# A change to a kernel

A Trainium2 kernel in raw Bass. Each change is traced through the code before it is run; then its result is given, and at the end why.

## The inputs

From the reference program:

~~~python
kernel_name = 'mk_adj_ffn_d1_adj_r2_e188a3'
~~~

The reference program's inputs, by name, type and shape:

~~~text
x: float32 [3327, 128]
adj: float32 [3327, 3327]
L0_gnn_gat_W: float32 [3, 128, 128]
L0_gnn_gat_a: float32 [3, 256, 1]
L0_gnn_edge_Wih: float32 [384, 128]
L0_gnn_edge_Whh: float32 [384, 128]
L0_gnn_edge_bih: float32 [384]
L0_gnn_edge_bhh: float32 [384]
L0_gnn_node_Wih: float32 [384, 128]
L0_gnn_node_Whh: float32 [384, 128]
L0_gnn_node_bih: float32 [384]
L0_gnn_node_bhh: float32 [384]
L0_ffn_gamma: float32 [128]
L0_ffn_beta: float32 [128]
L0_ffn_Wr: float32 [128, 8]
L0_ffn_br: float32 [8]
L0_ffn_W1: float32 [8, 128, 256]
L0_ffn_b1: float32 [8, 256]
L0_ffn_W2: float32 [8, 256, 128]
L0_ffn_b2: float32 [8, 128]
~~~

## The kernel

This version passes the check below. Parts that the changes do not touch are left out, as marked.

~~~python
from contextlib import ExitStack
import concourse.bass as bass
from concourse import mybir
import numpy as np
N = 3327
H = 128
HEADS = 3
TILES = -(-N // 128)
# ... lines 9 to 15 stand in the diff
SLOTS = 4
ALPHA = 0.2
NEG_INF = -9e15
LOWEST = -3e38
EPS = 1e-5
# ... lines 21 to 24 left out
BLOCKS = NP // BLOCK
SCORES = 2 * HEADS
STAT = 3
UW = 32
HE = H + SCORES + HEADS
GROWS = STAT * E
# ... lines 31 to 43 stand in the diff
            pick_expert[E * q + e, e, :] = 1.0
    iota = np.tile(np.arange(-E, 0, dtype=np.float32), (128, 1))
    return ident, sum_parts, pick_score, pick_expert, iota
class InOrder:
    def __init__(self, engine, semaphore):
        self.engine, self.semaphore, self.value = engine, semaphore, 0
    def done(self, instruction):
        instruction.then_inc(self.semaphore, 1)
        self.value = self.value + 1
        self.engine.wait_ge(self.semaphore, self.value)
GRU = {
    "pe": ["edge gates", "edge candidate", "heads", "node"],
# ... lines 56 to 65 left out
def tiles_by_four(engine, first, end, body):
    rounds = (end - first) // SLOTS
    with engine.Fori(0, rounds) as p:
        for k in range(SLOTS):
            body(SLOTS * p + (first + k), k)
    for t in range(first + rounds * SLOTS, end):
        body(t, t % SLOTS)
class Steps:
    def __init__(self, engine, who, g, own=None):
        self.engine, self.who, self.g, self.own = engine, who, g, own
        self.signals, self.chain = [], 0
    def after(self, semaphore, who, name, back=0):
# ... lines 78 to 85 left out
    def end(self):
        assert self.signals == GRU[self.who], self.signals
        assert self.own is None or self.chain == GRU["settled"], self.chain
def graph_layer_kernel(nc, x, x_t, adj_rows, adj_cols, diag, ident_in, sum_parts_in, pick_score_in,
# ... lines 90 to 95 left out
    AX = mybir.AxisListType
    ctx = ExitStack()
    with ctx:
        def sb(name, shape, dt=f32):
            return ctx.enter_context(nc.sbuf_tensor(name, shape, dt))
        def sem(name):
            return ctx.enter_context(nc.semaphore(name))
        psum = ctx.enter_context(nc.psum_tensor("psum", [128, 8 * 512], f32))
        bank = [psum[:, b * 512:(b + 1) * 512] for b in range(8)]
        h = sb("h", [128, TILES, HE])
        h_t = sb("h_t", [128, NP])
        support = sb("support", [128, NP])
        big = sb("big", [128, TILES * CHUNK])
# ... lines 109 to 116 stand in the diff
        off_diag = sb("off_diag", [128, 128])
        zero_bf = sb("zero_bf", [128, 512], bf16)
        bn = sb("bn", [128, TILES, 6])
        stats = sb("stats", [128, 6, TILES])
        neg_max = sb("neg_max", [128, HEADS, TILES])
        denom = sb("denom", [128, HEADS, TILES])
        inv_denom = sb("inv_denom", [128, HEADS, TILES])
# ... lines 124 to 130 stand in the diff
        minus_count = sb("minus_count", [1, len(CHUNKS)])
        flag_f = sb("flag_f", [1, 1])
        flag = sb("flag", [1, 1], i32)
        pick_score = node_w[0:32, :, :].rearrange("p k f -> p (k f)").rearrange("p (r c) -> p r c", r=SCORES)
        h_feat = h[:, :, 0:H]
        x_nodes = support[:, :].rearrange("p (t f) -> p t f", f=H)
        gat_wt_sb = heads[:, 1, 0:HEADS * H].rearrange("p (i f) -> p i f", i=HEADS)
        NU = TILES * SCORES
        u_all = heads[:, 2, 0:NU].rearrange("p (t i s) -> p t i s", i=HEADS, s=2)
# ... lines 140 to 158 stand in the diff
            views, at = [], 0
            for width in widths:
                views.append(buffer[:, at:at + width])
                at += width
            assert at <= buffer.shape[-1], (at, buffer.shape)
            return views
        (x_feat, xn, w1_f, w2_f) = carve(
            big[:, 0:RING * CHUNK + 2 * HEADS * CHUNK], [NP, NP, E * HID, E * HID])
        (wih_n, whh_n) = (node_w[:, k, :] for k in range(2))
        (wih_e, whh_e) = carve(big[:, (RING + 2 * HEADS) * CHUNK:], [3 * H] * 2)
# ... lines 169 to 191 left out
        gparts = gparts_f.rearrange("p (t q e) -> p t q e", q=STAT, e=E)
        first, second, where, gap, w_first, w_second = (small_f[:, k * TILES:(k + 1) * TILES] for k in range(6))
        act_f = work[:, 4096:4096 + 4 * BLOCK]
        act_h = act_f.rearrange("p (b a n) -> p b a n", b=2, a=HALVES)
        prod_h = heads[:, 0, 0:4 * BLOCK].rearrange("p (b a n) -> p b a n", b=2, a=HALVES)
        y_sb = heads[:, 1, 0:2 * BLOCK].rearrange("p (b n) -> p b n", b=2)
        x_in = [sem("x_in0"), sem("x_in1")]
        small_in, gatw_in, consts = sem("small_in"), sem("gatw_in"), sem("consts")
        dve_order, pool_order = sem("dve_order"), sem("pool_order")
        h_ready, ht_psum, ht_ready = sem("h_ready"), sem("ht_psum"), sem("ht_ready")
# ... lines 202 to 228 stand in the diff
        dense_in = sem("dense_in")
        by_pe, by_act, by_dve, dense_order = sem("by_pe"), sem("by_act"), sem("by_dve"), sem("dense_order")
        n_turned, n_normed, n_back, n_input = (sem(f"n_{n}") for n in ("turned", "normed", "back", "input"))
        l_psum, l_gap, l_weights, l_parts, l_turned, l_gates, l_rows = (
            sem(f"l_{n}") for n in ("psum", "gap", "weights", "parts", "turned", "gates", "rows"))
        m_hid, m_gate, m_act, m_prod, m_used, m_out = (
            sem(f"m_{n}") for n in ("hid", "gate", "act", "prod", "used", "out"))
        m_stored = [sem("m_stored0"), sem("m_stored1")]
        dve_waits, pool_waits = sem("dve_waits"), sem("pool_waits")
        NCH = len(CHUNKS)
        EARLY_LOADS = 12
        parities = range(2)
        GROUPS = [(q, range(4 * q, min(4 * q + 4, TILES))) for q in range(-(-TILES // 4))]
        def stretches(c):
            for third, (t0, t1) in enumerate(THIRDS):
                yield t0, t0 + SLOT, (3 * c + third) % 2 * SLOT
            yield THIRDS[2][0] + SLOT, TILES, 2 * SLOT
        block = ctx.enter_context(nc.Block())
        @block.sync
        def _(sp):
            for k, (t0, t1) in enumerate(((0, 8), (8, TILES))):
                sp.dma_start(x_nodes[:, t0:t1, :], x[t0 * 128:t1 * 128, :].rearrange("(t p) f -> p t f", p=128))\
                    .then_inc(x_in[k], 16)
            for dst, src in ((ident[:, :], ident_in), (sum_parts[:, :], sum_parts_in),
                             (pick_score[:, :, :], pick_score_in)):
                sp.dma_start(dst, src).then_inc(small_in, 16)
            sp.dma_start(gat_wt_sb, gat_w_t.rearrange("i p f -> p i f")).then_inc(gatw_in, 16)
            for i in range(HEADS):
# ... lines 257 to 265 stand in the diff
                c0, w = CHUNKS[c]
                t0, t1 = THIRDS[third]
                n = 3 * c + third
                if n >= 2:
                    sp.wait_ge(used, TILES * ((n - 2) // 3) + THIRDS[(n - 2) % 3][1] + credit)
                for a, b, at in ((t0, t0 + SLOT, n % 2 * SLOT), (t0 + SLOT, t1, 2 * SLOT)):
# ... lines 272 to 280 stand in the diff
            signed = sp.value_load(flag[0:1, 0:1])
            sp.wait_ge(c_psum, NCH)
# ... lines 283 to 293 stand in the diff
                    if head > 0:
                        sp.wait_ge(r_max["signed"], TILES * head)
                    for s in parities:
                        sp.dma_start(rowbuf[:, s, :], scores_dram[HEADS * s + head].partition_broadcast(128))\
                            .then_inc(q_ready, 16)
                    with sp.Fori(0, TILES) as t:
                        sp.wait_ge(r_free_signed, TILES * head + t + 1)
                        sp.dma_start(row[0], adj_rows[bass.ds(t * 128, 128), :]).then_inc(r_in_signed, 16)
            with sp.Else():
                for t in range(TILES):
                    if t >= ROWS:
# ... lines 305 to 313 stand in the diff
                (b1_sb, b1.rearrange("e (a p) -> p e a", p=128)), (iota, iota_in),
                (wih_n, node_wih_t), (whh_n, node_whh_t),
                (b2_sb[0:E, :], b2), (b2_sb[E:2 * E, :], b2), (b2_sb[2 * E:3 * E, :], b2))
            assert len(early) == EARLY_LOADS
            for k, src in enumerate((edge_bih, edge_bhh, node_bih, node_bhh)):
# ... lines 319 to 323 left out
            def to_all(k, i0, out, first, end):
                return sp.dma_start(out[:, :, first:end],
                                    stats_dram[i0:i0 + HEADS, first:end].partition_broadcast(128)).then_inc(k, 16)
            sp.wait_ge(k_rows, 1)
            sp.dma_start(stats_dram[0:HEADS, :].rearrange("i (t p) -> (i t) p", p=128), by_row[:, 0, :])\
                .then_inc(k_stored, 16)
            for c, (c0, w) in enumerate(CHUNKS):
                for third, (t0, t1) in enumerate(THIRDS):
                    n = 3 * c + third
                    if n == 1:
                        sp.wait_ge(k_stored, 16)
                        to_all(k_in[0], 0, rowbuf, 0, CHUNK)
                        sp.wait_ge(k_rows, 2)
                        sp.dma_start(stats_dram[HEADS:2 * HEADS, :].rearrange("i (t p) -> (i t) p", p=128),
                                     by_row[:, 1, :]).then_inc(d_stored, 16)
# ... lines 339 to 345 stand in the diff
                    load_third(c, third, ring, g_w, SLOTS, g_in)
            sp.wait_ge(g_w, TILES * NCH + SLOTS)
            for dst, src in ((x_feat, x_t), (diag_bc, diag.partition_broadcast(128))):
                sp.dma_start(dst, src).then_inc(late_in, 16)
            sp.wait_ge(g_mm, TILES * NCH + FREE)
# ... lines 351 to 353 left out
            with sp.Fori(0, BLOCKS // 2) as g:
                for b in parities:
                    sp.wait_ge(m_out, 2 * g + b + 1 + FREE)
                    sp.dma_start(out_t[:, bass.ds((2 * g + b) * BLOCK, BLOCK)], y_sb[:, b, :])\
# ... lines 358 to 361 left out
        def _(pool):
            order = InOrder(pool, pool_order)
            nc.gpsimd.memset(zero_bf[:, :], 0.0).then_inc(consts, 1)
            order.done(nc.gpsimd.memset(off_diag[:, :], 1.0))
            nc.gpsimd.affine_select(out=off_diag[:, :], in_=off_diag[:, :], compare_op=ALU.not_equal,
                                    fill=0.0, base=0, pattern=[[-1, 128]], channel_multiplier=1)\
                .then_inc(consts, 1)
            def clear_diagonal(c, t, tile):
                c0, w = CHUNKS[c]
                if c0 <= t * 128 < c0 + w:
                    crossed = tile[:, t * 128 - c0:t * 128 - c0 + 128]
# ... lines 373 to 409 stand in the diff
        def _(act):
            def root(k):
                act.wait_ge(var_ready, k + 1)
                nc.scalar.activation(stats[:, 1, :], stats[:, 0, :], ACT.Sqrt).then_inc(root_ready, 1)
            def load_table(function):
                nc.scalar.activation(table_out[:, :], zero_bf[:, 0:1], function)
            root(0)
            for q in range(-(-TILES // 4)):
                n = min(4, TILES - 4 * q) * 128
# ... lines 419 to 442 stand in the diff
            def denominators_plain():
                nc.scalar.nop().then_inc(r_exp["plain"], HEADS + 1)
                load_table(ACT.Exp)
                with act.Fori(0, TILES // 2) as p:
                    for b in parities:
                        for i in range(HEADS):
                            k, n = (HEADS * b + i) % 2, HEADS * b + i
                            act.wait_ge(r_max["plain"], 2 * HEADS * p + (ROWS * HEADS + n + 1))
                            nc.scalar.activation(masked[k], masked[k], ACT.Exp, bias=row_min[:, b, i:i + 1],
                                                 scale=-1.0, accum_out=denom[:, i, bass.ds(2 * p + b, 1)])\
                                .then_inc(r_exp["plain"], 1)
                        nc.scalar.activation(neg_max[:, :, bass.ds(2 * p + b, 1)].squeeze(2), row_min[:, b, :],
                                             ACT.Copy).then_inc(r_exp["plain"], 1)
                act.wait_ge(r_exp["plain"], (HEADS + 1) * (TILES + 1))
            def denominators_signed():
                nc.scalar.nop().then_inc(r_exp["signed"], FREE)
                for head in range(HEADS):
                    with act.Fori(0, TILES // 2) as p:
                        for b in parities:
                            act.wait_ge(r_max["signed"], 2 * p + (TILES * head + b + 1))
                            nc.scalar.activation(masked[b], masked[b], ACT.Exp,
                                                 bias=neg_max[:, head, bass.ds(2 * p + b, 1)],
                                                 accum_out=denom[:, head, bass.ds(2 * p + b, 1)])\
                                .then_inc(r_exp["signed"], 1)
                act.wait_ge(r_exp["signed"], HEADS * TILES + FREE)
            with act.If(signed > 0):
                denominators_signed()
            with act.Else():
                denominators_plain()
            nc.scalar.nop().then_inc(rows_done, 1)
# ... lines 473 to 484 stand in the diff
                    if v == "signed":
                        with act.Fori(0, TILES) as t:
                            act.wait_ge(g_y, t + (TILES * c + 1))
                            place = wexp[:, 0:2, :, 0:w].rearrange("p b i c -> p (b i) c")
                            nc.scalar.activation(place, place, ACT.Exp, scale=-1.0).then_inc(g_e, 1)
                        continue
                    def tile(t, k):
                        n = TILES * c
                        slot = (n + k) % SLOTS
                        place = wexp[:, slot, LAST, 0:w]
                        act.wait_ge(g_w, t + (n + 1))
                        nc.scalar.activation(place, rowbuf[:, LAST, c0:c0 + w], ACT.Relu,
                                             bias=h[:, bass.ds(t, 1), H + SCORES + LAST]).then_inc(g_relu, 1)
# ... lines 498 to 500 left out
                        act.wait_ge(g_relu, t + (n + 1))
                        nc.scalar.activation(place, place, ACT.Exp, scale=-1.0).then_inc(g_e, 1)
# ... lines 503 to 511 left out
            nc.scalar.nop().then_inc(by_act, START)
# ... lines 513 to 535 left out
            for q, tiles in GROUPS:
                w = len(tiles) * 128
                act.wait_ge(n_back, q + 1)
                nc.scalar.activation(xn[:, q * 512:q * 512 + w], bank[q][:, 0:w], ACT.Identity, bias=beta_sb,
                                     scale=gamma_sb).then_inc(n_input, 1)
            act.wait_ge(l_gap, 1)
            nc.scalar.activation(w_first, gap, ACT.Sigmoid)
            nc.scalar.activation(w_second, gap, ACT.Sigmoid, scale=-1.0).then_inc(l_weights, 1)
# ... lines 544 to 559 left out
        def _(dve):
            order = InOrder(dve, dve_order)
# ... lines 562 to 598 left out
            nc.vector.memset(u_parts[:, :, :], 0.0).then_inc(u_clear, 1)
            normalise(lambda t: x_nodes[:, t, :], h_feat, h_ready, lambda q: dve.wait_ge(x_in[q >= 2], 16))
            dve.wait_ge(v_psum, 1)
            nc.vector.tensor_copy(w_att[:, :], bank[2][:, 0:SCORES]).then_inc(v_ready, 1)
            dve.wait_ge(u_clear, 1)
            order.done(nc.vector.memset(u_parts[:, :, UW:UW + 1], 1.0))
            dve.wait_ge(u_psum, 1)
            order.done(nc.vector.tensor_copy(heads[:, 2, 0:NU], bank[3][:, 0:NU]))
            for q in range(STAT):
                order.done(nc.vector.tensor_copy(u_part, u_all))
                for s in range(2):
                    for m in range(2):
                        at = UW * m + 1 + SCORES * q + HEADS * s
                        nc.vector.tensor_copy(u_parts[:, :, at:at + HEADS], u_part[:, :, :, s ^ m])
                order.done(nc.vector.tensor_copy(u_f32, u_part))
# ... lines 614 to 647 stand in the diff
            def maxima_plain():
                step = r_order["plain"]
                nc.vector.nop().then_inc(r_max["plain"], ROWS * HEADS)
                EACH = 6
                def clear_row(p, j):
                    b, turn = j % ROWS, j // ROWS
                    dve.wait_ge(r_in[b], 32 * p + 16 * (turn + 1))
                    crossed = row[b][:, bass.ds((EACH * p + j) * 128, 128)]
                    nc.vector.tensor_tensor(crossed, crossed, off_diag[:, :], ALU.mult).then_inc(step, 1)
                def mask_row(p, j):
                    b = j % ROWS
                    dve.wait_ge(step, 2 * EACH * p + (2 * j + 1))
                    nc.vector.tensor_scalar(row[b], row[b], 0.0, -NEG_INF, ALU.is_le, ALU.mult).then_inc(step, 1)
                def take(p, j, last=False):
                    ahead = (p, j + 1) if j < EACH - 1 else (p + 1, 0)
                    dve.wait_ge(step, 2 * EACH * p + (2 * j + 2))
                    for i in range(HEADS):
                        dve.wait_ge(r_exp["plain"], (HEADS + 1) * EACH * p + ((HEADS + 1) * j + (2, 3, 5)[i]))
                        apart(dve, dve_waits)
                        nc.vector.tensor_tensor_reduce(
                            out=masked[(HEADS * j + i) % 2], in0=row[j % ROWS], in1=rowbuf[:, i, :], scale=1.0,
                            scalar=-LOWEST, op0=ALU.add, op1=ALU.min, accum_out=row_min[:, j % 2, i:i + 1])\
                            .then_inc(r_max["plain"], 1)
# ... lines 671 to 675 left out
                dve.wait_ge(b_ready, HEADS * NCH)
# ... lines 677 to 681 left out
            def maxima_signed():
                scores_by_node()
                step = r_order["signed"]
                nc.vector.nop().then_inc(r_free_signed, 1)
# ... lines 686 to 729 left out
            nc.vector.reciprocal(inv_denom[:, :, :], inv_denom[:, :, :]).then_inc(k_ready, 1)
# ... lines 731 to 734 left out
            def keep(c):
                c0, w = CHUNKS[c]
                dve.wait_ge(g_mm, TILES * (c + 1) + FREE)
# ... lines 738 to 742 left out
            def products_signed():
                nc.vector.nop().then_inc(g_w, SLOTS)
                for c, (c0, w) in enumerate(CHUNKS):
                    if c < 2:
                        dve.wait_ge(k_in[c], 16)
                    for first, end, at in stretches(c):
                        dve.wait_ge(g_clear, 3 * c + min(first // SLOT, 2) + 1)
                        with dve.Fori(0, end - first) as p:
# ... lines 751 to 758 left out
                            dve.wait_ge(g_mm, p + (n + 2))
# ... lines 760 to 764 left out
                            last.then_inc(g_order_dve, 1)
                            dve.wait_ge(g_order_dve, p + (n + 1))
                            nc.vector.tensor_tensor(wadj[:, 0, :, 0:w], wadj[:, 0, :, 0:w],
                                                    wadj[:, 1, :, 0:w], ALU.add).then_inc(g_w, 1)
                    keep(c)
            def products_plain():
                nc.vector.nop().then_inc(g_w, SLOTS)
                def distance(c, t, k):
                    c0, w = CHUNKS[c]
                    n = TILES * c
                    dve.wait_ge(g_w, t + (n + 1))
# ... lines 776 to 779 left out
                def product(c, t, k, place):
                    c0, w = CHUNKS[c]
                    n = TILES * c
                    dve.wait_ge(g_e, t + (n + 1))
                    dve.wait_ge(g_mm, t + (n + 1))
                    nc.vector.tensor_tensor(wadj[:, k % 2, :, 0:w], wexp[:, (n + k) % SLOTS, :, 0:w],
                                            ring[:, bass.ds(place, 1), 0:w].broadcast_to([128, HEADS, w]),
                                            ALU.mult).then_inc(g_w, 1)
                dve.wait_ge(k_in[0], 16)
                distance(0, 0, 0)
                for c in range(NCH):
                    for first, end, at in stretches(c):
                        if c > 0 and first == SLOT:
                            keep(c - 1)
                        dve.wait_ge(g_clear, 3 * c + min(first // SLOT, 2) + 1)
# ... lines 795 to 813 left out
            nc.vector.nop().then_inc(by_dve, START)
            nc.vector.nop().then_inc(dense_order, START)
# ... lines 816 to 863 left out
            nc.vector.tensor_tensor(gap, first, second, ALU.subtract).then_inc(l_gap, 1)
# ... lines 865 to 873 left out
            nc.vector.nop().then_inc(l_parts, 1)
            for q, tiles in GROUPS:
                w = len(tiles) * 128
                dve.wait_ge(l_gates, q + 1)
                nc.vector.tensor_copy(gates_t[0:GROWS, q * 512:q * 512 + w],
                                      gates_bf[0:GROWS, q * 512:q * 512 + w])\
                    .then_inc(l_rows, 1 if q < len(GROUPS) - 1 else BLOCKS - q)
            nc.vector.nop().then_inc(m_prod, FREE)
            nc.vector.nop().then_inc(m_out, FREE)
            for b in parities:
                nc.vector.nop().then_inc(m_stored[b], 16)
            with dve.Fori(0, BLOCKS // 2) as gg:
                for gb in parities:
# ... lines 887 to 895 left out
                    dve.wait_ge(m_used, 2 * E * gg + (E * (gb + 1) + FREE))
# ... lines 897 to 901 left out
        def _(pe):
            pe.wait_ge(small_in, 48)
            pe.wait_ge(consts, 2)
# ... lines 905 to 909 left out
            for q in range(len(GROUPS) + 1):
                if q < len(GROUPS):
                    pe.wait_ge(h_ready, q + 1)
                    if q >= 2:
                        pe.wait_ge(ht_ready, q - 1)
                    for t in GROUPS[q][1]:
                        last = nc.tensor.transpose(bank[q % 2][:, t % 4 * 128:(t % 4 + 1) * 128], h[:, t, 0:H],
                                                   ident[:, :])
                    last.then_inc(ht_psum, 1)
                if q == 1:
                    pe.wait_ge(v_ready, 1)
                if q >= 1:
                    pe.wait_ge(ht_ready, q)
                    for t in GROUPS[q - 1][1]:
# ... lines 924 to 1001 stand in the diff
                    if c >= 2:
                        pe.wait_ge(g_kept, HEADS * (c - 1))
# ... lines 1004 to 1022 stand in the diff
                sum_heads("plain")
            nc.tensor.nop().then_inc(by_pe, START)
            pe.wait_ge(g_kept, HEADS * (NCH - 1))
            pe.wait_ge(early_in, 16 * (EARLY_LOADS + 2))
            with pe.Fori(0, BLOCKS // 2) as gg:
                for b in parities:
                    here = bass.ds((2 * gg + b) * BLOCK, BLOCK)
                    at = Steps(pe, "pe", 2 * gg + b)
                    attention = gru_tmp[:, b, 0, :]
                    def both(out, gru, a, inp):
                        wih, whh = gru_w[gru]
                        nc.tensor.matmul(out[:, 0:BLOCK], wih[:, a * H:(a + 1) * H], inp, start=True, stop=False)
# ... lines 1035 to 1045 left out
                    pe.wait_ge(g_kept, HEADS * NCH)
# ... lines 1047 to 1085 left out
            nc.tensor.nop().then_inc(m_used, FREE)
# ... lines 1087 to 1099 left out
            def down(gg, n):
# ... lines 1101 to 1106 left out
                pe.wait_ge(m_prod, 2 * E * gg + (n + 1 + FREE))
# ... lines 1108 to 1122 left out
def kernel(**inputs):
# ... lines 1124 to 1132 left out
    ident, sum_parts, pick_score, pick_expert, iota = host_constants()
# ... lines 1134 to 1157 left out
~~~

## The check

Each version is built for the chip and then run in the instruction-level simulator with its race detector on. The run must end, and the outputs must be finite and agree with the reference within bounds. A version can fail by a data race, a semaphore race, a deadlock, NaN or inf, wrong values, a read of memory that it has not written, or a refusal by the build. The simulator fills memory that was never written with NaN and refuses most reads of bytes that still belong to an earlier tile. The race detector takes semaphore waits and drains, with what follows from them, as order. Queue order serves between TensorE's matmuls and transposes, except in the row-tile case below; on another engine it does not order a compute instruction's write after an earlier compute instruction's read, whatever the distance. It also counts as data races, when nothing orders them, two engines on one PSUM bank and 32-partition quadrant, reads included; two matmuls from different row tiles of one tiling mode into one bank and quadrant; and two Pool instructions in which different Q7 cores both read or both write the same 16 partitions, the cores being counted from each operand's start partition. A wait on an engine's compute instruction covers its earlier compute instructions. Most reads of SBUF or PSUM bytes last written under another tensor's name are refused, padding included.

## Change 1, to the kernel above

~~~diff
--- before.py
+++ after.py
@@ -9,7 +9,8 @@
 NP = TILES * 128
 CHUNK = 512
 CHUNKS = [(c, min(CHUNK, NP - c)) for c in range(0, NP, CHUNK)]
-PARTS = ((0, 12), (12, TILES))
+QUADS = [(t, min(t + 4, TILES)) for t in range(0, TILES, 4)]
+NQ = len(QUADS)
 THIRDS = ((0, 8), (8, 16), (16, TILES))
 SLOT = 8
 ROWS = 3
@@ -31,13 +32,15 @@
 FREE = 2
 def host_constants():
     ident = np.eye(128, dtype=np.float32)
-    sum_parts = np.zeros((32, 32), np.float32)
-    for q in range(STAT):
-        for r in range(SCORES):
-            sum_parts[1 + SCORES * q + r, r] = 1.0
+    sum_parts = np.zeros((128, 32), np.float32)
+    for j in range(4):
+        sum_parts[UW * j, 0] = 1.0
+        for q in range(STAT):
+            for r in range(SCORES):
+                sum_parts[UW * j + 1 + SCORES * q + r, 1 + r] = 1.0
     pick_score = np.zeros((32, SCORES, 128), np.float32)
     for r in range(SCORES):
-        pick_score[r, r, :] = -1.0
+        pick_score[1 + r, r, :] = -1.0
     pick_expert = np.zeros((32, E, 128), np.float32)
     for q in range(STAT):
         for e in range(E):
@@ -109,8 +112,6 @@
         rowbuf = sb("rowbuf", [128, HEADS, NP])
         heads = sb("heads", [128, HEADS, NP])
         work = sb("work", [128, 12 * CHUNK])
-        h_tile = sb("h_tile", [128, 2, H])
-        u_tile = sb("u_tile", [128, SLOTS, 2 * UW], bf16)
         node_w = sb("node_w", [128, 2, 3 * H])
         u_parts = sb("u_parts", [128, TILES, 2 * UW], bf16)
         ident = sb("ident", [128, 128])
@@ -124,7 +125,7 @@
         row_max = sb("row_max", [128, 3])
         table_out = sb("table_out", [128, 1])
         by_row = sb("by_row", [HEADS * TILES, 2, 128])
-        sum_parts = sb("sum_parts", [32, 32])
+        sum_parts = sb("sum_parts", [128, 32])
         att_vec = sb("att_vec", [128, HEADS, 2])
         w_att = sb("w_att", [128, SCORES])
         row_min = sb("row_min", [128, 2, HEADS])
@@ -140,19 +141,17 @@
         u_f32 = heads[:, 2, NU:2 * NU].rearrange("p (t i s) -> p t i s", i=HEADS, s=2)
         u_part = heads[:, 2, 2 * NU:3 * NU].bitcast(bf16)[:, 0:NU]\
             .rearrange("p (t i s) -> p t i s", i=HEADS, s=2)
-        score_parts = heads[0:32, 0, :]
+        score_parts = heads[:, 0, :]
         scores = heads[0:32, 1, :]
-        scaled = heads[0:32, 2, 0:2 * CHUNK].rearrange("p (b c) -> p b c", b=2)
+        scaled = work[0:32, 8 * CHUNK:10 * CHUNK].rearrange("p (b c) -> p b c", b=2)
         cols = big[:, :].rearrange("p (t c) -> p t c", t=TILES)
-        masks = work[:, 0:SLOTS * CHUNK].bitcast(bf16).rearrange("p (b m c) -> p b m c", b=SLOTS, m=2)
-        row = [support[:, :]] + [big[:, i * NP:(i + 1) * NP] for i in range(2)]
+        masks = work[:, 0:8 * CHUNK].bitcast(bf16).rearrange("p (b m t c) -> p b m t c", b=2, m=2, t=4)
+        row = [heads[:, 2, :]] + [big[:, i * NP:(i + 1) * NP] for i in range(2)]
         masked = [big[:, (2 + i) * NP:(3 + i) * NP] for i in range(2)]
         edge_mask = row[1]
         masked_minus = work[:, 0:NP]
         RING = 2 * SLOT + 2
         ring = big[:, 0:RING * CHUNK].rearrange("p (t c) -> p t c", t=RING)
-        ring_h = heads[:, :, :].rearrange("p i n -> p (i n)")[:, 0:RING * CHUNK]\
-            .rearrange("p (t c) -> p t c", t=RING)
         wadj = big[:, RING * CHUNK:(RING + 2 * HEADS) * CHUNK].rearrange("p (b i c) -> p b i c", b=2, i=HEADS)
         wexp = work[:, :].rearrange("p (b i c) -> p b i c", b=SLOTS, i=HEADS)
         def carve(buffer, widths):
@@ -202,27 +201,25 @@
         var_ready, root_ready = sem("var_ready"), sem("root_ready")
         v_psum, v_ready, u_clear, u_psum, u_ready = (sem(n) for n in (
             "v_psum", "v_ready", "u_clear", "u_psum", "u_ready"))
-        a_in = [sem("a_in0"), sem("a_in1")]
-        a_clear, a_tile, a_mask, a_used, a_kept = (sem(f"a_{n}") for n in (
-            "clear", "tile", "mask", "used", "kept"))
+        a_in = [sem(f"a_in{i}") for i in range(3)]
+        a_clear, a_mask, a_used, a_kept = (sem(f"a_{n}") for n in ("clear", "mask", "used", "kept"))
+        e_used, e_kept = sem("e_used"), sem("e_kept")
         s_psum, s_scaled, s_ready, s_stored = sem("s_psum"), sem("s_scaled"), sem("s_ready"), sem("s_stored")
         b_psum, b_ready, c_psum, c_ready, f_ready = (sem("b_psum"), sem("b_ready"), sem("c_psum"),
                                                      sem("c_ready"), sem("f_ready"))
+        m_count = sem("m_count")
         PATHS = ("plain", "signed")
         r_in = [sem(f"r_in{i}") for i in range(ROWS)]
         r_in_signed, r_free_signed = sem("r_in_signed"), sem("r_free_signed")
         r_max, r_exp, r_order = ({v: sem(f"{n}_{v}") for v in PATHS} for n in ("r_max", "r_exp", "r_order"))
         q_ready = sem("q_ready")
-        h_in = [sem(f"h_in{i}") for i in range(3)]
-        h_clear, h_copied, h_used, h_sums, h_kept = (sem(f"h_{n}") for n in (
-            "clear", "copied", "used", "sums", "kept"))
         rows_done = sem("rows_done")
         k_ready, k_psum, k_rows, k_stored = (sem(f"k_{n}") for n in ("ready", "psum", "rows", "stored"))
         k_in = [sem("k_in0"), sem("k_in1")]
         d_stored, d_in = sem("d_stored"), sem("d_in")
         g_in = [sem(f"g_in{i}") for i in range(3)]
         g_y, g_e, g_w, g_mm, g_kept = (sem(f"g_{n}") for n in ("y", "e", "w", "mm", "kept"))
-        g_clear, g_relu, g_order_dve, g_tile = (sem(f"g_{n}") for n in ("clear", "relu", "order_dve", "tile"))
+        g_clear, g_relu, g_order_dve = (sem(f"g_{n}") for n in ("clear", "relu", "order_dve"))
         early_in, pick_in, pick_ready, late_in, t_ready = (sem(n) for n in (
             "early_in", "pick_in", "pick_ready", "late_in", "t_ready"))
         biases_in = sem("biases_in")
@@ -257,9 +254,9 @@
                 sp.dma_start(att_vec[:, i, :], gat_a[i].rearrange("(s p) o -> p (s o)", p=128),
                              allow_slow_non_contiguous=True).then_inc(gatw_in, 16)
             for c, (c0, w) in enumerate(CHUNKS):
-                for part, (t0, t1) in enumerate(PARTS):
+                for part, (t0, t1) in enumerate(THIRDS):
                     if c > 0:
-                        sp.wait_ge(a_used, TILES * (c - 1) + t1 + SLOTS)
+                        sp.wait_ge(e_used, TILES * (c - 1) + t1)
                     src = adj_cols[t0 * 128:t1 * 128, c0:c0 + w].rearrange("(t p) c -> p t c", p=128)
                     sp.dma_start(cols[:, t0:t1, 0:w], src).then_inc(a_in[part], 16)
             def load_third(c, third, to, used, credit, loaded):
@@ -272,9 +269,9 @@
                     if a < b:
                         sp.dma_start(to[:, at:at + b - a, 0:w], adj_cols[a * 128:b * 128, c0:c0 + w]
                                      .rearrange("(t p) c -> p t c", p=128)).then_inc(loaded[third], 16)
-            sp.wait_ge(h_ready, len(GROUPS))
+            sp.wait_ge(u_ready, 1)
             sp.dma_start(row[0], adj_rows[0:128, :]).then_inc(r_in[0], 16)
-            sp.wait_ge(a_used, TILES * NCH + SLOTS)
+            sp.wait_ge(e_used, TILES * NCH)
             for t in range(1, ROWS):
                 sp.dma_start(row[t], adj_rows[t * 128:(t + 1) * 128, :]).then_inc(r_in[t], 16)
             sp.wait_ge(f_ready, 1)
@@ -283,11 +280,8 @@
             sp.wait_ge(b_ready, HEADS * NCH)
             with sp.If(signed > 0):
                 sp.wait_ge(s_ready, NCH)
-                sp.dma_start(scores_dram, scores[0:SCORES, :]).then_inc(s_stored, 16)
+                sp.dma_start(scores_dram, scores[1:1 + SCORES, :]).then_inc(s_stored, 16)
                 sp.wait_ge(s_stored, 16)
-                for c in range(NCH):
-                    for third in range(3):
-                        load_third(c, third, ring_h, h_used, FREE, h_in)
                 for t in range(ROWS):
                     sp.wait_ge(r_in[t], 16)
                 for head in range(HEADS):
@@ -305,9 +299,6 @@
                         sp.wait_ge(r_max["plain"], HEADS * (t + 1))
                         sp.dma_start(row[t % ROWS], adj_rows[t * 128:(t + 1) * 128, :])\
                             .then_inc(r_in[t % ROWS], 16)
-                    if t % 4 < 3:
-                        load_third(t // 4, t % 4, ring_h, h_used, FREE, h_in)
-                load_third(NCH - 1, 2, ring_h, h_used, FREE, h_in)
             early = (
                 (gat_w_sb, gat_w.rearrange("i p f -> p i f")), (wr_sb, wr), (br_bc, br.partition_broadcast(128)),
                 (gamma_sb, gamma.rearrange("(p a) -> p a", a=1)), (beta_sb, beta.rearrange("(p a) -> p a", a=1)),
@@ -339,7 +330,6 @@
                     if n == 3:
                         to_all(k_in[1], 0, rowbuf, CHUNK, NP)
                         sp.wait_ge(d_stored, 16)
-                        sp.wait_ge(h_sums, 1)
                         to_all(d_in, HEADS, heads, 0, NP)
                         sp.dma_start(wih_e, edge_wih_t).then_inc(early_in, 16)
                         sp.dma_start(whh_e, edge_whh_t).then_inc(early_in, 16)
@@ -373,37 +363,20 @@
                     order.done(nc.gpsimd.affine_select(
                         out=crossed, in_=crossed, compare_op=ALU.not_equal, fill=0.0, base=0,
                         pattern=[[-1, 128]], channel_multiplier=1))
-            pool.wait_ge(u_ready, 1)
-            for c, (c0, w) in enumerate(CHUNKS):
-                for part, (t0, t1) in enumerate(PARTS):
+            pool.wait_ge(consts, 2)
+            for c in range(NCH):
+                for part, (t0, t1) in enumerate(THIRDS):
                     pool.wait_ge(a_in[part], 16 * (c + 1))
                     for t in range(t0, t1):
                         clear_diagonal(c, t, cols[:, t, :])
                     nc.gpsimd.nop().then_inc(a_clear, 1)
-                    def copy_vectors(t, k):
-                        n = TILES * c
-                        pool.wait_ge(a_used, t + (n + 1))
-                        nc.gpsimd.tensor_copy(u_tile[:, (n + k) % SLOTS, :],
-                                              u_parts[:, bass.ds(t, 1), :].squeeze(1)).then_inc(a_tile, 1)
-                    tiles_by_four(pool, t0, t1, copy_vectors)
-            def feed(to, loaded, cleared, used, copied):
-                for c in range(NCH):
-                    for third, (t0, t1) in enumerate(THIRDS):
-                        at = (3 * c + third) % 2 * SLOT
-                        pool.wait_ge(loaded[third], (32 if third == 2 else 16) * (c + 1))
-                        for t in range(t0, t1):
-                            clear_diagonal(c, t, to[:, at + t - t0 if t < t0 + SLOT else SLOT + t - t0, :])
-                        nc.gpsimd.nop().then_inc(cleared, 1)
-                        with pool.Fori(0, (t1 - t0) // 2) as p:
-                            for b in parities:
-                                t = 2 * p + (t0 + b)
-                                pool.wait_ge(used, TILES * c + 1 + t)
-                                nc.gpsimd.tensor_copy(h_tile[:, b, 0:H], h[:, bass.ds(t, 1), 0:H].squeeze(1))\
-                                    .then_inc(copied, 1)
-            pool.wait_ge(h_ready, len(GROUPS))
-            feed(ring_h, h_in, h_clear, h_used, h_copied)
-            pool.wait_ge(h_used, TILES * NCH + FREE)
-            feed(ring, g_in, g_clear, g_mm, g_tile)
+            for c in range(NCH):
+                for third, (t0, t1) in enumerate(THIRDS):
+                    at = (3 * c + third) % 2 * SLOT
+                    pool.wait_ge(g_in[third], (32 if third == 2 else 16) * (c + 1))
+                    for t in range(t0, t1):
+                        clear_diagonal(c, t, ring[:, at + t - t0 if t < t0 + SLOT else SLOT + t - t0, :])
+                    nc.gpsimd.nop().then_inc(g_clear, 1)
             pool.wait_ge(pick_in, 16)
             nc.gpsimd.tensor_copy(pick_bf[0:32, :, :], pick32[0:32, :, :]).then_inc(pick_ready, 1)
         @block.scalar
@@ -419,24 +392,21 @@
                 act.wait_ge(ht_psum, q + 1)
                 nc.scalar.activation(h_t[:, q * 512:q * 512 + n], bank[q % 2][:, 0:n], ACT.Copy)\
                     .then_inc(ht_ready, 1)
-            for c in range(NCH + 1):
-                if c < NCH:
-                    c0, w = CHUNKS[c]
-                    act.wait_ge(a_used, TILES * (c + 1) + SLOTS)
-                    nc.scalar.activation(score_parts[:, c0:c0 + w], bank[c % 2][0:32, 0:w], ACT.Copy)\
-                        .then_inc(a_kept, 1)
-                    act.wait_ge(s_psum, c + 1)
-                    if c >= 2:
-                        act.wait_ge(s_ready, c - 1)
-                    nc.scalar.activation(scaled[:, c % 2, 0:w], bank[2 + c % 2][0:32, 0:w], ACT.Copy,
-                                         scale=ALPHA).then_inc(s_scaled, 1)
-                if c >= 1:
-                    c0, w = CHUNKS[c - 1]
-                    for i in range(HEADS):
-                        q = HEADS * (c - 1) + i
-                        act.wait_ge(b_psum, q + 1)
-                        nc.scalar.activation(rowbuf[:, i, c0:c0 + w], bank[4 + q % 2][:, 0:w], ACT.Copy)\
-                            .then_inc(b_ready, 1)
+            for c, (c0, w) in enumerate(CHUNKS):
+                act.wait_ge(a_used, NQ * (c + 1))
+                nc.scalar.activation(score_parts[:, c0:c0 + w], bank[c % 2][:, 0:w], ACT.Copy).then_inc(a_kept, 1)
+                act.wait_ge(e_used, TILES * (c + 1))
+                nc.scalar.activation(support[:, c0:c0 + w], bank[2 + c % 2][:, 0:w], ACT.Copy).then_inc(e_kept, 1)
+                act.wait_ge(s_psum, c + 1)
+                if c >= 2:
+                    act.wait_ge(s_ready, c - 1)
+                nc.scalar.activation(scaled[:, c % 2, 0:w], bank[4][0:32, 0:w], ACT.Copy, scale=ALPHA)\
+                    .then_inc(s_scaled, 1)
+                for i in range(HEADS):
+                    q = HEADS * c + i
+                    act.wait_ge(b_psum, q + 1)
+                    nc.scalar.activation(rowbuf[:, i, c0:c0 + w], bank[5 + q % 2][:, 0:w], ACT.Copy)\
+                        .then_inc(b_ready, 1)
             act.wait_ge(consts, 2)
             act.wait_ge(f_ready, 1)
             signed = act.value_load(flag[0:1, 0:1])
@@ -473,12 +443,8 @@
             act.wait_ge(k_psum, 1)
             nc.scalar.activation(by_row[:, 0, :], bank[7][0:HEADS * TILES, 0:128], ACT.Copy, scale=-1.0)\
                 .then_inc(k_rows, 1)
-            act.wait_ge(h_sums, 1)
-            for q in range(NCH):
-                c0, w = CHUNKS[q]
-                nc.scalar.activation(support[:, c0:c0 + w], bank[q][:, 0:w], ACT.Copy).then_inc(h_kept, 1)
             act.wait_ge(k_psum, 2)
-            nc.scalar.activation(by_row[:, 1, :], bank[7][0:HEADS * TILES, 128:256], ACT.Copy).then_inc(k_rows, 1)
+            nc.scalar.activation(by_row[:, 1, :], bank[6][0:HEADS * TILES, 0:128], ACT.Copy).then_inc(k_rows, 1)
             LAST = HEADS - 1
             def exponentials(v):
                 for c, (c0, w) in enumerate(CHUNKS):
@@ -614,34 +580,35 @@
                 if q < STAT - 1:
                     order.done(nc.vector.tensor_tensor(u_all, u_all, u_f32, ALU.subtract))
             nc.vector.nop().then_inc(u_ready, 1)
-            for c in range(NCH + 1):
-                if c < NCH:
-                    w = CHUNKS[c][1]
-                    def make_masks(t, k):
-                        n = TILES * c
-                        place = (n + k) % SLOTS
-                        dve.wait_ge(a_used, t + (n + 1))
-                        tile = cols[:, bass.ds(t, 1), 0:w].squeeze(1)
-                        nc.vector.tensor_scalar(masks[:, place, 0, 0:w], tile, 0.0, None, ALU.is_gt)
-                        nc.vector.tensor_scalar(masks[:, place, 1, 0:w], tile, 0.0, None, ALU.is_lt)\
-                            .then_inc(a_mask, 1)
-                    for part, (t0, t1) in enumerate(PARTS):
-                        dve.wait_ge(a_clear, 2 * c + part + 1)
-                        tiles_by_four(dve, t0, t1, make_masks)
-                if c >= 1:
-                    c0, w = CHUNKS[c - 1]
-                    dve.wait_ge(s_scaled, c)
-                    nc.vector.tensor_tensor(scores[:, c0:c0 + w], scaled[:, (c - 1) % 2, 0:w],
-                                            bank[2 + (c - 1) % 2][0:32, 0:w], ALU.max).then_inc(s_ready, 1)
-                    order.done(nc.vector.tensor_reduce(minus_count[:, c - 1:c], score_parts[0:1, c0:c0 + w], AX.X,
-                                                       ALU.max))
+            def make_scores(c):
+                c0, w = CHUNKS[c]
+                dve.wait_ge(s_scaled, c + 1)
+                nc.vector.tensor_tensor(scores[:, c0:c0 + w], scaled[:, c % 2, 0:w], bank[4][0:32, 0:w], ALU.max)\
+                    .then_inc(s_ready, 1)
+                dve.wait_ge(s_ready, c + 1)
+                nc.vector.tensor_reduce(minus_count[:, c:c + 1], scores[0:1, c0:c0 + w], AX.X, ALU.max)\
+                    .then_inc(m_count, 1)
+            for c, (c0, w) in enumerate(CHUNKS):
+                for g, (t0, t1) in enumerate(QUADS):
+                    n = NQ * c + g
+                    dve.wait_ge(a_clear, 3 * c + min(t0 // SLOT, 2) + 1)
+                    if n >= 2:
+                        dve.wait_ge(a_used, n - 1)
+                    for m, sign in enumerate((ALU.is_gt, ALU.is_lt)):
+                        last = nc.vector.tensor_scalar(masks[:, n % 2, m, 0:t1 - t0, 0:w], cols[:, t0:t1, 0:w],
+                                                       0.0, None, sign)
+                    last.then_inc(a_mask, 1)
+                    if c >= 1 and g == 3:
+                        make_scores(c - 1)
+            make_scores(NCH - 1)
+            dve.wait_ge(m_count, NCH)
             order.done(nc.vector.tensor_reduce(flag_f[:, :], minus_count[:, :], AX.X, ALU.max))
             nc.vector.tensor_copy(flag[:, :], flag_f[:, :]).then_inc(f_ready, 1)
             dve.wait_ge(f_ready, 1)
             signed = dve.value_load(flag[0:1, 0:1])
             def scores_by_node():
                 dve.wait_ge(c_psum, NCH)
-                by_node = bank[6][:, 0:NU].rearrange("p (t r) -> p t r", r=SCORES)
+                by_node = bank[7][:, 0:NU].rearrange("p (t r) -> p t r", r=SCORES)
                 nc.vector.tensor_copy(h[:, :, H:H + SCORES], by_node)
                 nc.vector.tensor_scalar(h[:, :, H + SCORES:HE], by_node[:, :, 0:HEADS], -1.0, None, ALU.mult)\
                     .then_inc(c_ready, 1)
@@ -924,78 +891,64 @@
                         last = nc.tensor.matmul(bank[3][:, t * SCORES:(t + 1) * SCORES],
                                                 h_t[:, t * 128:(t + 1) * 128], w_att[:, :], start=True, stop=True)
             last.then_inc(u_psum, 1)
-            def clear(out):
-                m = out.shape[0]
-                return nc.tensor.matmul(out, zero_bf[:, 0:m], zero_bf[:, 0:out.shape[1]], start=True, stop=False)
-            def close(out):
-                m = out.shape[0]
-                return nc.tensor.matmul(out, zero_bf[:, 0:m], zero_bf[:, 0:out.shape[1]], start=False, stop=True)
+            def add_scores(c):
+                c0, w = CHUNKS[c]
+                pe.wait_ge(a_kept, c + 1)
+                if c >= 1:
+                    pe.wait_ge(s_ready, c)
+                nc.tensor.matmul(bank[4][0:32, 0:w], sum_parts[:, :], score_parts[:, c0:c0 + w], start=True,
+                                 stop=True).then_inc(s_psum, 1)
+            def spread_scores(c, i):
+                c0, w = CHUNKS[c]
+                q = HEADS * c + i
+                pe.wait_ge(s_ready, c + 1)
+                if q >= 2:
+                    pe.wait_ge(b_ready, q - 1)
+                nc.tensor.matmul(bank[5 + q % 2][:, 0:w], pick_score[:, i, :], scores[:, c0:c0 + w], start=True,
+                                 stop=True).then_inc(b_psum, 1)
+            def turn_scores(c):
+                c0, w = CHUNKS[c]
+                for t in range(c0 // 128, (c0 + w) // 128):
+                    last = nc.tensor.matmul(bank[7][:, t * SCORES:(t + 1) * SCORES], scores[:, t * 128:(t + 1) * 128],
+                                            ident[0:32, 1:1 + SCORES], start=True, stop=True)
+                last.then_inc(c_psum, 1)
             pe.wait_ge(u_ready, 1)
-            for c in range(NCH + 2):
-                if 1 <= c <= NCH:
-                    c0, w = CHUNKS[c - 1]
-                    pe.wait_ge(a_kept, c)
-                    if c >= 3:
-                        pe.wait_ge(s_ready, c - 2)
-                    nc.tensor.matmul(bank[2 + (c - 1) % 2][0:32, 0:w], sum_parts[:, :],
-                                     score_parts[:, c0:c0 + w], start=True, stop=True).then_inc(s_psum, 1)
-                if c >= 2:
-                    c0, w = CHUNKS[c - 2]
-                    pe.wait_ge(s_ready, c - 1)
-                    for i in range(HEADS):
-                        q = HEADS * (c - 2) + i
-                        if q >= 2:
-                            pe.wait_ge(b_ready, q - 1)
-                        nc.tensor.matmul(bank[4 + q % 2][:, 0:w], pick_score[:, i, :], scores[:, c0:c0 + w],
-                                         start=True, stop=True).then_inc(b_psum, 1)
-                    for t in range(c0 // 128, (c0 + w) // 128):
-                        last = nc.tensor.matmul(bank[6][:, t * SCORES:(t + 1) * SCORES],
-                                                scores[:, t * 128:(t + 1) * 128], ident[0:32, 0:SCORES],
-                                                start=True, stop=True)
-                    last.then_inc(c_psum, 1)
-                if c < NCH:
-                    w = CHUNKS[c][1]
-                    parts = bank[c % 2][0:32, 0:w]
-                    if c == 0:
-                        nc.tensor.nop().then_inc(a_used, SLOTS)
-                    def add_up(t, k, first=False, last=False):
-                        n = TILES * c
-                        place = (n + k) % SLOTS
-                        pe.wait_ge(a_tile, t + (n + 1))
-                        pe.wait_ge(a_mask, t + (n + 1))
-                        nc.tensor.matmul(parts, u_tile[:, place, 0:UW], masks[:, place, 0, 0:w], start=first,
-                                         stop=False)
-                        done = nc.tensor.matmul(parts, u_tile[:, place, UW:2 * UW], masks[:, place, 1, 0:w],
-                                                start=False, stop=last)
-                        done.then_inc(a_used, 1)
-                        return done
-                    for t in range(SLOTS):
-                        add_up(t, t, first=t == 0)
-                    tiles_by_four(pe, SLOTS, TILES - 1, add_up)
-                    add_up(TILES - 1, (TILES - 1) % SLOTS, last=True)
+            for c, (c0, w) in enumerate(CHUNKS):
+                for g, (t0, t1) in enumerate(QUADS):
+                    n = NQ * c + g
+                    if g == 0 and c >= 2:
+                        pe.wait_ge(a_kept, c - 1)
+                        pe.wait_ge(e_kept, c - 1)
+                    pe.wait_ge(a_mask, n + 1)
+                    for m in range(2):
+                        for j in range(t1 - t0):
+                            last = nc.tensor.matmul(
+                                bank[c % 2][UW * j:UW * (j + 1), 0:w], u_parts[:, t0 + j, UW * m:UW * (m + 1)],
+                                masks[:, n % 2, m, j, 0:w], start=g == 0 and m == 0,
+                                stop=m == 1 and t0 + j + 4 >= TILES)
+                    last.then_inc(a_used, 1)
+                    for t in range(t0, t1):
+                        last = nc.tensor.matmul(bank[2 + c % 2][:, 0:w], h[:, t, 0:H], cols[:, t, 0:w],
+                                                start=t == 0, stop=t == TILES - 1)
+                    last.then_inc(e_used, t1 - t0)
+                    if c >= 1 and g == 1:
+                        add_scores(c - 1)
+                    if c >= 1 and g >= NQ - HEADS:
+                        spread_scores(c - 1, g - (NQ - HEADS))
+                if c >= 1:
+                    turn_scores(c - 1)
+            add_scores(NCH - 1)
+            for i in range(HEADS):
+                spread_scores(NCH - 1, i)
+            turn_scores(NCH - 1)
             pe.wait_ge(f_ready, 1)
             signed = pe.value_load(flag[0:1, 0:1])
             pe.wait_ge(c_ready, 1)
-            pe.wait_ge(b_ready, HEADS * NCH)
-            for c, (c0, w) in enumerate(CHUNKS):
-                last = clear(bank[c][:, 0:w])
-                if c == 0:
-                    last.then_inc(h_used, FREE)
-                for first, end, at in stretches(c):
-                    with pe.Fori(0, (end - first) // 2) as p:
-                        for b in parities:
-                            pe.wait_ge(h_copied, 2 * p + (TILES * c + first + b + 1))
-                            nc.tensor.matmul(bank[c][:, 0:w], h_tile[:, b, 0:H],
-                                             ring_h[:, bass.ds(2 * p + (at + b), 1), 0:w].squeeze(1), start=False,
-                                             stop=False).then_inc(h_used, 1)
-                last = close(bank[c][:, 0:w])
-            last.then_inc(h_sums, 1)
             pe.wait_ge(rows_done, 1)
             nc.tensor.transpose(bank[7][0:HEADS * TILES, 0:128], neg_max[:, :, :].rearrange("p i t -> p (i t)"),
                                 ident[:, :]).then_inc(k_psum, 1)
-            pe.wait_ge(h_kept, NCH)
             pe.wait_ge(k_ready, 1)
-            nc.tensor.transpose(bank[7][0:HEADS * TILES, 128:256], inv_denom[:, :, :].rearrange("p i t -> p (i t)"),
+            nc.tensor.transpose(bank[6][0:HEADS * TILES, 0:128], inv_denom[:, :, :].rearrange("p i t -> p (i t)"),
                                 ident[:, :]).then_inc(k_psum, 1)
             def sum_heads(v):
                 for c, (c0, w) in enumerate(CHUNKS):
@@ -1004,19 +957,12 @@
                     sums = [bank[3 * (c % 2) + i][:, 0:w] for i in range(HEADS)]
                     if c == 0:
                         nc.tensor.nop().then_inc(g_mm, FREE)
-                    def add_pair(p, first=False, last=False):
-                        for b in parities:
-                            pe.wait_ge(g_tile, 2 * p + (TILES * c + b + 1))
-                            pe.wait_ge(g_w, 2 * p + (TILES * c + b + 1 + SLOTS))
-                            for i in range(HEADS):
-                                done = nc.tensor.matmul(sums[i], h_tile[:, b, 0:H],
-                                                        wadj[:, b if v == "plain" else 0, i, 0:w],
-                                                        start=first and b == 0, stop=last and b == 1)
-                            done.then_inc(g_mm, 1)
-                    add_pair(0, first=True)
-                    with pe.Fori(1, TILES // 2 - 1) as p:
-                        add_pair(p)
-                    add_pair(TILES // 2 - 1, last=True)
+                    for t in range(TILES):
+                        pe.wait_ge(g_w, TILES * c + t + 1 + SLOTS)
+                        for i in range(HEADS):
+                            done = nc.tensor.matmul(sums[i], h[:, t, 0:H], wadj[:, t % 2 if v == "plain" else 0, i, 0:w],
+                                                    start=t == 0, stop=t == TILES - 1)
+                        done.then_inc(g_mm, 1)
             with pe.If(signed > 0):
                 sum_heads("signed")
             with pe.Else():
~~~

### Trace

1. Hunks in order.
- Constants: `PARTS` goes; `QUADS`, `NQ` come. NP = 3328, TILES = 26, NCH = 7 (last chunk 256 wide), NQ = 7 (last quad holds 2 tiles).
- Host: `sum_parts` becomes [128, 32] with the count in column 0; `pick_score` uses rows 1 to 6.
- SBUF: `h_tile`, `u_tile`, `ring_h` go; `row[0]` moves to heads[:, 2], `scaled` to work, `score_parts` to 128 partitions, `masks` to two slots of four tiles.
- Semaphores: three `a_in`; `e_used`, `e_kept`, `m_count` added; `h_*`, `a_tile`, `g_tile` removed.
- SP: thirds of columns, `row[0]` after `u_ready`, no separate h pass, no `h_sums` wait.
- Pool: only diagonal clearing.
- ACT: `support` filled from banks 2/3 per chunk; scores from bank 4; spreads from banks 5/6.
- DVE: quad masks, `make_scores`.
- PE: column-tiled score sums, edge sums, unrolled `sum_heads` reading `h` directly.

2. Layout. `masks` takes 8*512 fp32 words = 8192 bf16 = 2*2*4*512, so the view fits. `scaled` is work columns 4096 to 5120, clear of `masks` and inside 6144. SBUF shrinks by 1536 bytes; `sum_parts` stays 128 bytes per partition.

3. Score matmuls. Outputs are `bank[c % 2][UW * j:UW * (j + 1), 0:w]` with K = 128, M = 32: column tiles 0, 32, 64, 96. Could one `start` clear another's sum? The Trainium skill states that the clear covers the bank times the quadrants written, so each j owns its bits. `start` is at g = 0, m = 0 once per j. `stop` at m = 1: tiles 22, 23 (g = 5, j = 2, 3) and 24, 25; t = 20 gives 24, not >= 26. All 128 partitions are written before ACT copies `bank[c % 2][:, 0:w]`. All use row tile 0, so the row-tile rule is not touched.

4. Arithmetic. `u_parts[:, :, UW:UW + 1]` is 1.0, so the minus mask gives the count in row 32j. `sum_parts` puts it in output row 0 and scores in 1 to 6. The maximum of alpha*x and x leaves a nonnegative count alone. `pick_score` picks row 1+r, `ident[0:32, 1:1 + SCORES]` rows 1 to 6, and `scores[1:1 + SCORES, :]` is stored. These agree.

5. Mask slots. DVE at n >= 2 waits `a_used` n-1, meaning quads 0..n-2 are done; slot n%2 was last used by n-2. For n = 2: value 1. For n = 48: value 47. PE waits `a_mask` n+1, raised on the second `tensor_scalar`, which covers the first.

6. Column reload. `e_used` after a quad is 26c + t1. SP waits 26(c-1)+8, +16, +26, matching quads 1, 3, 6. Does this cover DVE's reads of `cols`? PE's edge matmul follows its wait on `a_mask`, so yes; Pool's clears precede through `a_clear` 3c+third+1. The next DMA on one `a_in` is issued only after Pool passed the last wait, so its count is unambiguous.

7. PSUM handovers. Banks 0/1 and 2/3 at c >= 2 wait `a_kept` and `e_kept` c-1, the copies of chunk c-2. Bank 4: ACT reads, DVE reads after `s_scaled`, PE rewrites after `s_ready` c. Banks 5/6: `b_ready` q-1 covers copy q-2. Bank 7 receives 156 columns, nothing accumulates there. Earlier tenants of banks 0 to 3 end before `u_ready` and `ht_ready`.

8. Cycle search, middle chunk c = 3. DVE at g = 3 needs `a_used` 23: PE quads 0 and 1, finished before PE reaches `add_scores(2)`. That one needs `a_kept` 3 and `s_ready` 2, both from earlier work (`make_scores(1)` ran in chunk 2). ACT then scales, DVE's `make_scores(2)` gets `s_scaled` 3, and PE's `spread_scores(2, 0)` at g = 4 gets `s_ready` 3. ACT first had to finish chunk 1's spreads, issued in PE's chunk 2. For i = 2, q = 8 waits `b_ready` 7, the copy of q = 6, issued two quads back. At the end `add_scores(6)` needs `s_ready` 6, given at DVE chunk 6, g = 3. No cycle.

9. `row[0]` in heads[:, 2]. The last reader of the u scratch is inside an `order.done` before the `u_ready` nop, so SP's load is ordered. `scaled` no longer sits there. The later `to_all(d_in, HEADS, heads, 0, NP)` lost its `h_sums` wait. Does anything still read heads? It follows `d_stored`, which follows `k_rows` 2, `k_psum` 2 and `k_ready`, raised by DVE after the maxima; PE's reads of `scores` and `score_parts` precede the transposes in its queue. Ordered.

10. `support` now fills early. `x_nodes` shares it, but `e_used` comes after `a_mask`, which DVE raises after normalising. Nothing printed writes `support` again before the GRU use; left-out lines cannot be checked.

11. Removed PE wait on `b_ready` 21 before bank 6 is reused. In the plain path DVE waits `b_ready` itself; in both paths ACT's `rows_done` follows its own waits on `r_exp`, which cover its earlier spread copies. PE's transpose into bank 6 waits `rows_done`. Bank 7's transpose waits `c_ready`. The second transpose left bank 7, so it no longer needs ACT's first copy done. `masked` in `big` is written only after `b_ready` 21 or `c_psum` 7, both after all edge matmuls.

12. `sum_heads`. Tile t waits `g_w` 26c+t+5; `g_mm` rises once per tile, and `product` waits t+n+1 with FREE = 2, so slot t%2 is released by t-2. Since 26c is even, parities agree. `scores_by_node` writes only columns 128 to 136 of `h`, while PE reads 0 to 127. Banks 0 to 5 are free after `rows_done` and `c_ready`.

13. Operands. DVE's score maximum has one PSUM input; `then_inc(e_used, t1 - t0)` has a precedent above 1 in `l_rows`. Pool touches no PSUM and each operand starts at partition 0.

14. Weighing. No fault follows from the printed lines. The riskiest access is the whole-`heads` DMA without `h_sums`; `sp.wait_ge(d_stored, 16)` closes it through `k_ready`. The remaining doubt is left-out code that could use a removed name or `support` as scratch. The forecast is a pass.

Verdict before the run: it passes the check (chance of passing: 80 in 100).

### Result

The version passed the check. It also gave the right result on a Trainium2 chip.

## Why change 1 passed

A near version failed with a data race:

~~~text
PsumBankConflict: PSUM bank conflict (core 0): PE WRITE(psum) and the earlier Activation READ(psum) both use PSUM bank 7, partitions 0-31, and nothing orders them: the earlier instruction is Activation instruction #156 and engine PE is only synchronized with Activation instructions through #155.
Prior Instruction I-821 : ACT Activation wait:S[k_psum]>=1 out=[dt.float32@by_row_set:[[256, 78], [1, 128]]] in=[dt.float32@psum_set+3584:[[4096, 78], [1, 128]], 0, -1, 0] func=ActivationFunctionType.Copy  update:S[k_rows]++1
[cut]
~~~

From that version to this one:

~~~diff
--- before.py
+++ after.py
@@ -445,5 +445,5 @@
                 .then_inc(k_rows, 1)
             act.wait_ge(k_psum, 2)
-            nc.scalar.activation(by_row[:, 1, :], bank[7][0:HEADS * TILES, 128:256], ACT.Copy).then_inc(k_rows, 1)
+            nc.scalar.activation(by_row[:, 1, :], bank[6][0:HEADS * TILES, 0:128], ACT.Copy).then_inc(k_rows, 1)
             LAST = HEADS - 1
             def exponentials(v):
@@ -949,5 +949,5 @@
                                 ident[:, :]).then_inc(k_psum, 1)
             pe.wait_ge(k_ready, 1)
-            nc.tensor.transpose(bank[7][0:HEADS * TILES, 128:256], inv_denom[:, :, :].rearrange("p i t -> p (i t)"),
+            nc.tensor.transpose(bank[6][0:HEADS * TILES, 0:128], inv_denom[:, :, :].rearrange("p i t -> p (i t)"),
                                 ident[:, :]).then_inc(k_psum, 1)
             def sum_heads(v):
~~~

The easiest place to break was the second statistics transpose. The change deletes PE's `pe.wait_ge(h_kept, NCH)`. In the passing kernel that wait also put this transpose after ACT's first copy out of bank 7, because ACT raised `h_kept` later in its own order. What remains is `pe.wait_ge(k_ready, 1)`, raised by DVE; it says nothing of that copy.

The near version kept the second transpose in `bank[7][0:HEADS * TILES, 128:256]`. The message names ACT's read that waits `k_psum` >= 1, instruction #156, with PE synchronized only through #155. The PE write is likely that second transpose. Disjoint columns do not help: the message names bank 7, partitions 0-31, and the Trainium skill (PSUM) keeps engines apart by bank and quadrant.

This version writes `bank[6][0:HEADS * TILES, 0:128]`. ACT's earlier reads of bank 6, the spreads through `bank[5 + q % 2]`, precede its `rows_done` nop, and PE passes `pe.wait_ge(rows_done, 1)` first; ACT's waits on `r_exp` before that nop cover them. `scores_by_node` reads bank 7 before `c_ready`, which PE awaits. ACT's second statistics copy reads bank 6 only after `k_psum` 2.

The trace in hindsight. The forecast was right. Step 11 decided it: "The second transpose left bank 7, so it no longer needs ACT's first copy done", which is what the near version's message shows. Step 14 ranked the `heads` DMA as riskiest, though step 11's bank was the one that broke in the near version; its closing chain through `d_stored` and `k_ready` holds. Step 1's `h_*` is too wide: `h_ready` stays. Recounted: the mask waits 1 and 47, the `b_ready` value 7, columns 128 to 136, and 156 columns in bank 7. Step 10 rested on left-out lines for `support`, and step 13's `l_rows` precedent on the unprinted value of `BLOCKS`. The pass settles, for the simulator and on the path it ran, the doubt about `support`; it also settles step 14's about removed names, and shows that the `e_used` increment is accepted; it does not show the value of `BLOCKS`. The correct chip run agrees.

To carry over. When a change removes a stage, list what its waits ordered besides that stage, and check each PSUM bank that a later TensorE write shares with another engine's read by bank and quadrant, not by column.
